# A change to a kernel

A Trainium2 kernel in raw Bass for eight cores. Each change is traced through the code before it is run; then its result is given, and at the end why.

## The inputs

From the reference program:

~~~python
kernel_name = 'mk_conv_attn_hybrid_d4_conv_nchw256_r4_e91ed0'
~~~

The reference program's inputs, by name, type and shape, before any split over the cores:

~~~text
x: float32 [4, 64, 32, 32]
L0_conv_ln1_w: float32 [2, 64]
L0_conv_ln1_b: float32 [2, 64]
L0_conv_in_proj_w: float32 [2, 256, 64]
L0_conv_conv_w: float32 [2, 128, 1, 3, 3]
L0_conv_conv_b: float32 [2, 128]
L0_conv_x_proj_w: float32 [2, 4, 36, 128]
L0_conv_dt_proj_w: float32 [2, 4, 128, 4]
L0_conv_dt_proj_b: float32 [2, 4, 128]
L0_conv_A_log: float32 [2, 512, 16]
L0_conv_Ds: float32 [2, 512]
L0_conv_out_norm_w: float32 [2, 128]
L0_conv_out_norm_b: float32 [2, 128]
L0_conv_out_proj_w: float32 [2, 64, 128]
L1_conv_w_reduce: float32 [16, 64]
L1_conv_b_reduce: float32 [16]
L1_conv_w_span: float32 [144, 16]
L1_conv_b_span: float32 [144]
L2_attn_Wh: float32 [64, 16]
L2_attn_bh: float32 [16]
L2_attn_Wl: float32 [64, 16]
L2_attn_bl: float32 [16]
L2_attn_Wg: float32 [64, 64]
L2_attn_bg: float32 [64]
L2_ffn_Wr: float32 [64, 8]
L2_ffn_br: float32 [8]
L2_ffn_ln_g: float32 [8, 64]
L2_ffn_ln_b: float32 [8, 64]
L2_ffn_W1: float32 [8, 64, 256]
L2_ffn_b1: float32 [8, 256]
L2_ffn_W2: float32 [8, 256, 64]
L2_ffn_b2: float32 [8, 64]
L3_attn_Wq: float32 [64, 32]
L3_attn_Wv: float32 [64, 32]
L3_attn_Vw: float32 [32]
L3_ffn_gate_w: float32 [16, 64]
L3_ffn_lattice_weights: float32 [16, 64, 64]
L3_ffn_out_w: float32 [64, 64]
L3_ffn_out_b: float32 [64]
L3_ffn_ln_g: float32 [64]
L3_ffn_ln_b: float32 [64]
~~~

## The kernel

This version passes the check below. Parts that the changes do not touch are left out, as marked.

~~~python
from contextlib import ExitStack
import concourse.bass as bass
from concourse import mybir
F32 = mybir.dt.float32
BF16 = mybir.dt.bfloat16
F32R = mybir.dt.float32r
ACT = mybir.ActivationFunctionType
ALU = mybir.AluOpType
AX = mybir.AxisListType
CORES, B, C, HW = 8, 4, 64, 32
SHARERS = CORES // B
L = HW * HW
# ... lines 13 to 16 left out
LAYERS, DI, NS, KD, R = 2, 128, 16, 4, 4
DH = DI // 2
MS = NS // 2
PAIRS = KD * MS
UNITS = 2 * PAIRS
ORDER = (0, 2, 1, 3)
TAPS, PE_TAPS, ACT_TAPS = 9, 3, 3
# ... lines 24 to 60 left out
    at, out = 0, {}
    for name, rows, cols, row0 in spec:
# ... lines 63 to 91 left out
        self.sem, self.per = sem, per
    def at(self, turn=0, j=None):
        return turn * self.per + (self.per if j is None else j)
def program(nc, x, entry_w, layer_w, shared_w, pick_w, select_w, out):
    ctx = ExitStack()
    with ctx:
        def sb(name, shape, dt=F32):
            return ctx.enter_context(nc.sbuf_tensor(name, shape, dt))
        def pb(name):
            return ctx.enter_context(nc.psum_tensor(name, [128, L], F32))
        def flag(name, per=1):
            return Flag(ctx.enter_context(nc.semaphore(name)), per)
        EW = [sb(f"entry_weights_{i}", [128, ENTRY_COLS]) for i in range(LAYERS)]
        LW = [sb(f"layer_weights_{i}", [128, LAYER_COLS]) for i in range(LAYERS)]
        SW = sb("shared_weights", [128, SHARED_COLS])
        pick = sb("pick", [3 * 32, E3, 128], BF16)
        pick_bc = sb("pick_bc", [128, 2 * MS, 128], F32R)
        bc_rows = sb("bc_rows", [C, L])
        bc_store = nc.dram_tensor("bc_store", (LAYERS, 2, 4 * NS, L), F32, kind="Internal").ap()
        b_turned = sb("b_turned", [128, 2, TB * 2 * NS])
        def lw(layer, name, a=0, n=None):
            at, rows, cols, row0 = (ENTRY if name in ENTRY else LAYER)[name]
            table = (EW if name in ENTRY else LW)[layer]
            return table[row0:row0 + rows, at + a:at + (cols if n is None else a + n)]
# ... lines 116 to 122 stand in the diff
        conv_sum = ysum = sb("ysum", [DI, L])
        u_row = sb("u_row", [DI, L])
        u_col = sb("u_col", [DI, L])
        fourth = sb("fourth", [128, 4, L])
        parts = sb("parts", [128, 2, L], F32R)
        W_dt = sb("W_dt", [DI, LAYERS, KD * DI])
        soft, delta = sb("soft", [DI, 4, L]), sb("delta", [DI, KD, L])
        lqhk = sb("lqhk", [128, 2, L])
        step_low, step_high = lqhk, delta
        du_high, du_low = soft[:, 0:2, :], soft[:, 2:4, :]
        pick_in = delta[:, 0:2, :].rearrange("p a b -> p (a b)")
        A_exp = sb("A_exp", [DI, LAYERS, KD * NS])
        A_neg = sb("A_neg", [DI, LAYERS, KD * NS])
        D_sum = sb("D_sum", [DI, LAYERS])
        in_w = sb("in_w", [128, LAYERS, 2 * DI])
        zeros = sb("zeros", [128, DH])
        in_bias = sb("in_bias", [DI, LAYERS, 2])
        join_w = sb("join_w", [DI, LAYERS, 128])
        nrm_buf = sb("nrm", [DI, L])
# ... lines 142 to 149 left out
        halves = [slice(h * HALF, (h + 1) * HALF) for h in range(2)]
# ... lines 151 to 154 left out
        next_sq, next_rs = b_all[:, 0, :], b_all[:, 1, :]
        next_nrm = u_col[:]
        bias_z = u_row
        own = slice(0, C), slice(C, 128)
# ... lines 159 to 188 left out
        P_y, P_b, P_c, P_m = pb("P_y"), pb("P_b"), pb("P_c"), pb("P_m")
# ... lines 190 to 206 left out
        def image(ap):
            return ap.rearrange("p (a b) -> p a b", b=HW)
# ... lines 209 to 212 left out
        def take_bias(copy, t, P):
            return copy(in_bias[:, t, :], P[:, HALF:HALF + 2])
        def take_prepared(copy, t, P):
            copy(join_w[:, t, :], P[:, HALF + 128:HALF + 256])
            return copy(W_dt[:, t, :], P[:, 0:KD * DI])
        def pair_keys(k, s):
            return SHARERS * (128 * k + 16 * (PAIR_STEPS - s))
        def take_query(copy, a):
            rows = slice(32 * a, 32 * a + 32)
            return copy(query4[rows], P_m[rows, 0:2 * MINE].rearrange("p (g a) -> p a g", a=4)[:, a, :])
        def pair_columns(k, s, q):
            c = 32 * k + 4 * (PAIR_STEPS - 1 - s) + q
            return slice(c, c + 1)
        x_in, early_in, first_in, pick_arrived = (flag(n, 16) for n in ("x_in", "early_in", "first_in", "pick_arrived"))
        layer_in, late_in = [flag(f"layer_in_{t}", 32) for t in range(LAYERS)], flag("late_in", 32)
        cleared = flag("cleared", 5)
        ZEROS, PADDED, FRAME, ONES, WEIGHTS = range(1, 6)
        rate_exp, rate_out, last_half = map(flag, ("rate_exp", "rate_out", "last_half"))
        skip_sum = flag("skip_sum", 2)
        in_folded, prep_mm, prep_out = ([flag(f"{n}_{t}") for t in range(LAYERS)] for n in (
# ... lines 233 to 239 stand in the diff
        conv_mm, u_ready, col_ready = flag("conv_mm", 2), flag("u_ready", 2), flag("col_ready")
        pick_out = flag("pick_out")
        proj_mm, part_row, part_col = flag("proj_mm", 2), flag("part_row"), flag("part_col")
        dt_mm, soft_in, soft_last = flag("dt_mm", KD + 1), flag("soft_in", KD - 2), flag("soft_last")
        part_two = flag("part_two", 2)
# ... lines 245 to 275 left out
            if j in SHARED_PAIRS:
                return shared_half.sem, nth_shared(t, j)
            return pool_multiplied.sem, nth_pair(pair)
        def nth_shared(t, j):
            return shared_half.at(t, SHARED_PAIRS.index(j) + 1)
# ... lines 281 to 287 stand in the diff
            rs = flag("norm_rs", 4)
            def __init__(self, turn, pieces):
                self.turn, self.pieces = turn, pieces
                self.banks = [slice(h * HALF, h * HALF + p.stop - p.start) for h, p in enumerate(pieces)]
        n_attn, n_ffn, n_expert, n_add = (Norm(turn, quarters) for turn in range(4))
# ... lines 293 to 299 left out
        NEGATED, FRAMED, _, FRAMED_ALL, HID_OUT = range(1, 6)
        tap_mm, tap_out, tap_pair, tap_sum = (flag(n, m) for n, m in (
            ("tap_mm", TAPS), ("tap_out", TAPS), ("tap_pair", TAP_PAIRS), ("tap_sum", TAPS - TAP_PAIRS)))
# ... lines 303 to 332 left out
        add_out = flag("add_out")
        lattice_mm, lattice_out, dup_out, wl_mm, mix_out, lat_mm, h3_out, last_out, y_ready = (flag(n, m) for n, m in (
            ("lattice_mm", 1), ("lattice_out", 1), ("dup_out", 1), ("wl_mm", E3 // 2), ("mix_out", E3 // 2),
            ("lat_mm", E3 // 2), ("h3_out", 2), ("last_out", 2), ("y_ready", 2)))
        weight_banks = [P[:, c:c + 2 * MINE] for c in (0, HALF) for P in (P_b, P_c)]
# ... lines 338 to 344 stand in the diff
            sp.dma_start(LW[0][:], layer_w[0]).then_inc(layer_in[0].sem, 16)
            sp.dma_start(pick_in, pick_w).then_inc(pick_arrived.sem, 16)
            sp.dma_start(EW[1][:], entry_w[1]).then_inc(layer_in[1].sem, 16)
            sp.dma_start(LW[1][:], layer_w[1]).then_inc(layer_in[1].sem, 16)
            sp.dma_start(pick[:], select_w).then_inc(late_in.sem, 16)
            sp.dma_start(SW[:, SCAN_COLS:], shared_w[:, SCAN_COLS:]).then_inc(late_in.sem, 16)
            lower, upper = slice(0, DH), slice(DH, DI)
            for t in range(LAYERS):
                def store_rows(c):
                    sp.wait_ge(bc_copied.sem, bc_copied.at(t, c + 1))
                    sp.dma_start(bc_store[t, c], bc_rows[:]).then_inc(bc_written.sem, 16)
                def load_rows(i):
                    load, (kind, j) = t * LOADS + i, ROW_LOADS[i]
                    kk, m = divmod(j, MS)
                    if (kind, j) in (("B", 1), ("B", 2 * MS + 1)):
                        sp.wait_ge(bc_written.sem, bc_written.at(t, 16 * (kk // 2 + 1)))
                    if load >= 3:
                        sp.wait_ge(*used(load - 3))
                    for q, rows in enumerate((lower, upper)):
                        row = bc_store[t, kk // 2, 2 * NS * (kind == "C") + NS * (kk % 2) + q * MS + m, :]
                        sp.dma_start(slots[load % 3][rows], row.unsqueeze(0).broadcast_to([DH, L])).then_inc(
                            slot_in[load % 3].sem, 16)
                def spread_steps(kk):
                    g, i = t * KD + kk, kk % 2
                    sp.wait_ge(delta_out.sem, delta_out.at(t, kk + 2))
                    if g >= 2:
                        sp.wait_ge(exp_out.sem, (g - 1) * 2 * MS)
                    for rows in (lower, upper):
                        sp.dma_start(step_low[rows, i, :], delta[lower, kk, :]).then_inc(low_step.sem, 16)
                def spread_du(kk):
                    g, i = t * KD + kk, kk % 2
                    sp.wait_ge(du_pool.sem, du_pool.at(t, kk))
                    if g >= 2:
                        sp.wait_ge(drive_out.sem, (g - 1) * MS)
                    for rows in (lower, upper):
                        sp.dma_start(du_low[rows, i, :], du_high[lower, i, :]).then_inc(low_du.sem, 16)
                def upper_steps(kk):
                    sp.wait_ge(*spread(t, kk, 0))
                    sp.dma_start(step_high[lower, kk, :], delta[upper, kk, :]).then_inc(high_step.sem, 16)
                def upper_du(kk):
                    sp.wait_ge(*spread(t, kk, 0, of_du=True))
                    sp.wait_ge(du_mm.sem, du_mm.at(t, kk + 2))
                    sp.dma_start(du_high[lower, kk % 2, :], du_high[upper, kk % 2, :]).then_inc(high_du.sem, 16)
# ... lines 388 to 402 left out
            sp.wait_ge(plain_wT.sem, plain_wT.at())
            sp.dma_start(gate_store, wT[96:96 + E2]).then_inc(gates_written.sem, 16)
            sp.wait_ge(gates_written.sem, gates_written.at())
            for e in range(SPREAD, E2):
                row = gate_store[e:e + 1, :].broadcast_to([128, L])
                sp.dma_start(gate_rows[e - SPREAD], row).then_inc(gate_row[e - SPREAD].sem, 16)
            sp.wait_ge(y_ready.sem, y_ready.at())
            sp.dma_start(out, result[:]).then_inc(stored.sem, 16)
            sp.wait_ge(stored.sem, 16)
        @block.gpsimd
# ... lines 413 to 421 stand in the diff
                        if i > 1:
# ... lines 423 to 428 stand in the diff
                    if g >= 2:
                        pool.wait_ge(drive_out.sem, (g - 1) * MS)
                    nc.gpsimd.tensor_tensor(du_high[:, kk % 2, :], delta[:, kk, :], (u_row if kk < 2 else u_col)[:],
                                            ALU.mult).then_inc(du_pool.sem, 1)
                def drive(j, dh):
# ... lines 434 to 442 left out
                    nc.gpsimd.tensor_tensor(drives_of[dh], (du_high if dh else du_low)[:, kk % 2, :],
                                            slots[load % 3], ALU.mult).then_inc(drive_out.sem, 1)
                def half_times_c(j):
# ... lines 446 to 448 left out
                    nc.gpsimd.tensor_tensor(place(pair, 1), place(pair, 1), slots[load % 3],
                                            ALU.mult).then_inc(shared_half.sem, 1)
# ... lines 451 to 511 left out
            for i in range(TAP_PAIRS):
                pool.wait_ge(tap_out.sem, 2 * i + 2)
                a, b = tapped[2 * i:2 * i + 2]
                nc.gpsimd.tensor_tensor(a, a, b, ALU.add).then_inc(tap_pair.sem, 1)
# ... lines 516 to 530 left out
        def _(act):
# ... lines 532 to 537 left out
            def inverse_root(var, root, turn, eps, P, rs, pieces, banks):
                for h, part in enumerate(pieces):
                    act.wait_ge(var.sem, var.at(turn, h + 1))
                    nc.scalar.activation(rs[:, part], P[:, banks[h]], ACT.Ln, bias=sw(eps)).then_inc(root.sem, 1)
                    act.wait_ge(root.sem, root.at(turn, 2 * h + 1))
                    nc.scalar.activation(rs[:, part], rs[:, part], ACT.Exp, scale=-0.5).then_inc(root.sem, 1)
            def rates(t):
                act.wait_ge(layer_in[t].sem, layer_in[t].at())
                nc.scalar.activation(A_exp[:, t, :], lw(t, "A_log"), ACT.Exp).then_inc(rate_exp.sem, 1)
            nc.scalar.preload_act_table_set("natural_log_exp_and_others")
            for t in range(LAYERS):
                square(ln_cen, ln_sq, t, P_b, next_sq, halves, halves)
# ... lines 550 to 585 stand in the diff
                    nc.scalar.activation(delta[:, kk, :], (P_y, P_c)[kk % 2][:], ACT.Identity,
                                         bias=lw(t, "dt_b", ORDER[kk], 1)).then_inc(soft_in.sem, 1)
                if t:
                    act.wait_ge(high_step.sem, high_step.at(t - 1))
                else:
                    act.wait_ge(pick_out.sem, 1)
                for h, part in enumerate(halves):
                    act.wait_ge(dt_mm.sem, dt_mm.at(t, h + 1))
                    nc.scalar.activation(delta[:, 0, part], P_m[:, part], ACT.Softplus,
                                         bias=lw(t, "dt_b", ORDER[0], 1)).then_inc(delta_out.sem, 1)
                nc.scalar.preload_act_table_set("natural_log_exp_and_others")
                def softplus_of(kk):
                    nc.scalar.preload_act_table_set("softplus")
# ... lines 599 to 603 left out
                    nc.scalar.preload_act_table_set("natural_log_exp_and_others")
                act.wait_ge(proj_mm.sem, proj_mm.at(t, 1))
                nc.scalar.copy(parts[0:64, 0, :], P_b[0:64]).then_inc(part_row.sem, 1)
                def take_b(c):
                    act.wait_ge(b_mm.sem, b_mm.at(t, c + 1))
                    nc.scalar.copy(b_turned[:, c, :], P_c[:, 0:TB * 2 * NS]).then_inc(b_out.sem, 1)
# ... lines 610 to 645 left out
                nc.scalar.copy(du_turned, image(P_y[:])).then_inc(du_act.sem, 1)
# ... lines 647 to 656 left out
                nc.scalar.copy(parts[0:64, 1, :], P_y[0:64]).then_inc(part_col.sem, 1)
                act.wait_ge(bc_written.sem, bc_written.at(t, 16))
                act.wait_ge(part_two.sem, part_two.at(t, 1))
                nc.scalar.copy(bc_rows[:], P_y[64:128]).then_inc(bc_copied.sem, 1)
                for j in TURNED[1:]:
# ... lines 662 to 666 left out
                    if more and turns:
                        act.wait_ge(du_mm.sem, du_mm.at(t, kk + 3))
                        nc.scalar.copy(du_turned, image(P_c[:])).then_inc(du_act.sem, 1)
# ... lines 670 to 684 left out
                    if j == 2 * MS:
                        act.wait_ge(summed.sem, 2 * (first + 2 * MS))
                        nc.scalar.copy(ysum[:], P_y[:]).then_inc(y_out.sem, 1)
# ... lines 688 to 691 left out
                    if j == 4:
                        act.wait_ge(late_in.sem, late_in.at())
                        act.wait_ge(skip_sum.sem, skip_sum.at(t, 1))
                        nc.scalar.activation(skips, sw("ident"), ACT.Identity,
                                             scale=D_sum[:, t:t + 1]).then_inc(skip_sum.sem, 1)
                    if j == 2 * MS + 4 and t + 1 < LAYERS:
                        rates(t + 1)
                    if j == 3 * MS:
                        act.wait_ge(y_out.sem, y_out.at(t, 1))
                        nc.scalar.activation(bias_z[:], zgate[:], ACT.Identity, scale=lw(t, "on_b")).then_inc(bz_out.sem, 1)
# ... lines 702 to 710 left out
            def top_turn_act(f):
                for h in range(2):
                    act.wait_ge(f.tr.sem, f.tr.at(f.turn, h + 1))
                    nc.scalar.copy(wT_parts[:, f.pieces[h]], P_m[0:96, f.banks[h]]).then_inc(f.wT.sem, 1)
            def exp_act(b):
                N = pair_keys(BLOCKS[b], 0)
                act.wait_ge(sc_dve.sem, sc_dve.at(0, 5 * b + 3))
                nc.scalar.activation(score[:, b % 2, 0:N], (P_y, P_b)[b % 2][:, 0:N], ACT.Exp,
                                     bias=col[:, 1, b:b + 1], accum_out=col[:, 2, b:b + 1]).then_inc(sc_exp.sem, 1)
            def turned_act(b):
# ... lines 721 to 724 left out
                nc.scalar.copy(probT[:, 0:N], P_c[:, 0:N]).then_inc(sc_T.sem, 1)
            act.wait_ge(late_in.sem, late_in.at())
            for i, rows in enumerate(own):
                act.wait_ge(ln_cen.sem, ln_cen.at(LAYERS, i + 1))
# ... lines 729 to 734 left out
            nc.scalar.activation(col[:, 3, 0:1], P_b[:, 0:1], ACT.Ln, bias=sw("eps5")).then_inc(group_act.sem, 1)
# ... lines 736 to 738 left out
            nc.scalar.activation(hid, P_m[:, 0:HALF], ACT.Relu).then_inc(group_act.sem, 1)
            norm_act(n_attn, "eps5")
            for j, (to, P, bias) in enumerate(((hk, P_b, "bh"), (lq, P_m, "bl"))):
                act.wait_ge(lh_mm.sem, j + 1)
                nc.scalar.activation(to, P[:], ACT.Identity, bias=sw(bias)).then_inc(lh_out.sem, 1)
            def exp_turned(n):
# ... lines 745 to 747 left out
                nc.scalar.copy(expd_T[:, n % 2, :], P_m[:]).then_inc(s_T.sem, 1)
            def denominators(h):
                act.wait_ge(av_mm.sem, av_mm.at(0, (h + 1) * TB // 2))
                nc.scalar.activation(rs[own[0], halves[h]], P_y[own[1], halves[h]], ACT.Ln).then_inc(den.sem, 1)
# ... lines 752 to 754 left out
            for n in range(TB):
                act.wait_ge(s_neg.sem, s_neg.at(0, n + 1))
                nc.scalar.activation(expd[:, n % 2, :], (P_b, P_c)[n % 2][:], ACT.Exp,
                                     bias=col[:, 1, n:n + 1]).then_inc(s_exp.sem, 1)
# ... lines 759 to 768 left out
            for h, rows in enumerate(own):
                nc.scalar.copy(x_parts[rows, h, :], normed2[rows]).then_inc(x_one.sem, 1)
# ... lines 771 to 773 left out
            for e in range(E2):
                for h, part in enumerate(halves):
# ... lines 776 to 778 left out
                    for r in range(2):
                        nc.scalar.activation(hidden[:, 2 * (e % 2) + r, part], (P_b, P_c)[r][:, part], ACT.Gelu,
                                             bias=b1g[:, 2 * e + r:2 * e + r + 1]).then_inc(up_gelu.sem, 1)
            norm_act(n_add, "eps5")
            nc.scalar.preload_act_table_set("exp_and_others")
            def value_act(i):
                act.wait_ge(pair_in.sem, V_TWO if i else V_ONE)
                nc.scalar.copy(value4[:, halves[i]], P_b[:, halves[i]]).then_inc(v4_out.sem, 1)
# ... lines 787 to 791 left out
            for b, k in enumerate(BLOCKS):
                for s in range(PAIR_STEPS):
                    g, N = PAIR_STEPS * b + s, pair_keys(k, s)
                    if g == 0:
# ... lines 796 to 798 left out
                        for q in range(4):
                            last = nc.scalar.activation(sums[0][:, q, 0:N], value4[:, 0:N], ACT.Tanh,
                                                        bias=query4[:, pair_columns(k, s, q)])
# ... lines 802 to 808 left out
                    if g == 2:
                        act.wait_ge(pair_in.sem, V_TOKENS)
                        nc.scalar.copy(u_col[:, 0:HALF], P_c[:, 0:HALF]).then_inc(vt_out.sem, 1)
# ... lines 812 to 819 left out
            for i, rows in enumerate(own):
                for half_rows in own:
                    last = nc.scalar.copy(twice[half_rows, i * MINE:(i + 1) * MINE], normed_mine[rows])
# ... lines 823 to 827 left out
        def _(dve):
            for t in range(LAYERS):
                if t == 0:
                    dve.wait_ge(first_in.sem, 16)
                    for j, name in enumerate(("in_x", "in_z")):
                        last = nc.vector.tensor_scalar(in_w[:, t, j * DI:(j + 1) * DI], lw(t, name), lw(t, "ln1_w"),
                                                       None, ALU.mult)
# ... lines 835 to 849 stand in the diff
                    if step:
                        dve.wait_ge(conv_tap.sem, conv_tap.at(t, conv_place(h, step - 1)))
# ... lines 852 to 861 stand in the diff
                        shifted, w = padded[:, r0:r0 + HW // 2, dx:dx + HW], lw(t, "conv_w", tap, 1)
                        if tap + 1 == TAPS:
                            dve.wait_ge(conv_mm.sem, conv_mm.at(t, h + 1))
                            total = image(P_b[:, part])
                        if step == 0:
                            ins = nc.vector.tensor_scalar(total, shifted, w, None, ALU.mult)
# ... lines 868 to 873 stand in the diff
                dve.wait_ge(rate_exp.sem, rate_exp.at(t))
                nc.vector.tensor_scalar(A_neg[:, t, :], A_exp[:, t, :], -1.0, None, ALU.mult).then_inc(rate_out.sem, 1)
                if t:
                    dve.wait_ge(drive_out.sem, drive_out.at(t - 1))
                for h, part in enumerate(halves):
                    dve.wait_ge(delta_out.sem, delta_out.at(t, h + 1))
                    nc.vector.tensor_tensor(du_high[:, 0, part], delta[:, 0, part], u_row[:, part],
                                            ALU.mult).then_inc(du_dve.sem, 1)
# ... lines 882 to 885 left out
                nc.vector.tensor_copy(bc_rows[:], P_b[64:128]).then_inc(bc_copied.sem, 1)
# ... lines 887 to 899 left out
                def scan(back, pair, dh):
# ... lines 901 to 910 left out
                    nc.vector.tensor_tensor_scan(
                        place(pair, dh)[:, back], decay[:, back], drive[:, back], 0.0,
                        ALU.mult, ALU.add).then_inc(scanned.sem, 1)
# ... lines 914 to 919 left out
                for j in TURNED:
# ... lines 921 to 924 left out
                    if j == 0:
                        dve.wait_ge(dt_mm.sem, dt_mm.at(t))
                        nc.vector.tensor_scalar(delta[:, KD - 1, :], P_c[:], lw(t, "dt_b", ORDER[KD - 1], 1), None,
                                                ALU.add).then_inc(soft_last.sem, 1)
# ... lines 929 to 937 left out
                for h, part in enumerate(halves):
                    nc.vector.tensor_tensor(image(ysum[:, part]), image(ysum[:, part]),
                                            turned(P_y[:])[:, h * HW // 2:(h + 1) * HW // 2],
                                            ALU.add).then_inc(y_out.sem, 1)
                dve.wait_ge(z_gate.sem, z_gate.at(t))
                for h, part in enumerate(halves):
                    dve.wait_ge(on_sq.sem, on_sq.at(t, h + 1))
                    nc.vector.scalar_tensor_tensor(nrm[:, part], P_m[:, part], lw(t, "on_w"), zgate[:, part],
                                                   ALU.mult, ALU.mult).then_inc(on_out.sem, 1)
                for h, part in enumerate(halves):
                    dve.wait_ge(on_out.sem, on_out.at(t, h + 1))
                    dve.wait_ge(on_rs.sem, on_rs.at(t, 2 * h + 2))
                    nc.vector.tensor_tensor(nrm[:, part], nrm[:, part], rs[:, part], ALU.mult).then_inc(on_out.sem, 1)
            def norm_piece(f, out, h):
                part = f.pieces[h]
                dve.wait_ge(f.rs.sem, f.rs.at(f.turn, 2 * h + 2))
                nc.vector.tensor_tensor(out[:, part], P_m[:, f.banks[h]], rs[:, part], ALU.mult).then_inc(f.out.sem, 1)
# ... lines 955 to 961 left out
            def top_choose(f, n, bias, take):
                def step(j, ins):
                    ins.then_inc(f.dve.sem, 1)
# ... lines 965 to 986 left out
            def top_weights(f, n):
                def step(j, ins):
                    ins.then_inc(f.dve.sem, 1)
# ... lines 990 to 1009 left out
            def max_dve(b):
# ... lines 1011 to 1013 left out
                nc.vector.tensor_tensor(masked, masked, sw("causal"), ALU.add).then_inc(sc_dve.sem, 1)
                dve.wait_ge(sc_dve.sem, sc_dve.at(0, base + 1))
                nc.vector.tensor_reduce(col[:, 0, b:b + 1], P[:, 0:N], AX.X, ALU.max).then_inc(sc_dve.sem, 1)
                dve.wait_ge(sc_dve.sem, sc_dve.at(0, base + 2))
                nc.vector.tensor_scalar(col[:, 1, b:b + 1], col[:, 0, b:b + 1], -1.0, None, ALU.mult).then_inc(sc_dve.sem, 1)
# ... lines 1019 to 1067 left out
            for i, part in enumerate(halves):
                if i:
                    nc.vector.memset(g_one[:, :, own[1]], 1.0).then_inc(g_out.sem, 1)
                    dve.wait_ge(g_mm.sem, g_mm.at())
                    nc.vector.tensor_tensor(g_one[:, :, own[0]], P_c[:, 0:TB * C].rearrange("p (t c) -> p t c", t=TB),
                                            sw("bg").unsqueeze(1).broadcast_to([128, TB, C]), ALU.add).then_inc(g_out.sem, 1)
                for rows in (slice(32, 64), slice(96, 128)):
                    nc.vector.scalar_tensor_tensor(lq[rows, part], P_m[rows, part], sw("bl")[rows], lq[rows, part],
                                                   ALU.add, ALU.subtract).then_inc(lh_two.sem, 1)
            for n in range(TB):
                dve.wait_ge(s_mm.sem, s_mm.at(0, n + 1))
                nc.vector.tensor_reduce(col[:, 0, n:n + 1], (P_b, P_c)[n % 2][:], AX.X, ALU.max).then_inc(s_max.sem, 1)
                dve.wait_ge(s_max.sem, s_max.at(0, n + 1))
                nc.vector.tensor_scalar(col[:, 1, n:n + 1], col[:, 0, n:n + 1], -1.0, None, ALU.mult).then_inc(s_neg.sem, 1)
                if n == 1:
                    dve.wait_ge(fold_mm.sem, 1)
                    nc.vector.tensor_tensor(b1g[:], P_y[:, FOLDED:FOLDED + 2 * E2], sw("b1"), ALU.add).then_inc(folded.sem, 1)
                if n == 0:
                    dve.wait_ge(n_attn.out.sem, n_attn.out.at(n_attn.turn))
                    nc.vector.tensor_tensor(X[:], X[:], normed, ALU.add).then_inc(skip_out.sem, 1)
            dve.wait_ge(skip_out.sem, skip_out.at())
            for h, part in enumerate(halves):
                rows = own[h]
                dve.wait_ge(den.sem, den.at(0, 2 * h + 2))
                nc.vector.tensor_tensor(sq[rows, part], P_y[own[0], part], rs[own[0], part],
                                        ALU.mult).then_inc(attn_out.sem, 1)
                dve.wait_ge(attn_out.sem, attn_out.at(0, 2 * h + 1))
                nc.vector.tensor_tensor(X[rows], X[rows], sq[rows, part], ALU.add).then_inc(attn_out.sem, 1)
# ... lines 1096 to 1104 left out
            for h, part in enumerate(halves):
                dve.wait_ge(top_expert.tr.sem, h + 1)
                nc.vector.tensor_copy(wT[96:96 + E2, part], P_m[96:96 + E2, part]).then_inc(plain_wT.sem, 1)
            for e in range(E2):
                for h, part in enumerate(halves):
# ... lines 1110 to 1117 left out
                    nc.vector.tensor_tensor(
                        gated[e % 2][:, :, part], hidden[:, 2 * (e % 2):2 * (e % 2) + 2, part],
                        weights[:, part].unsqueeze(1).broadcast_to([128, 2, HALF]), ALU.mult).then_inc(gate_out.sem, 1)
            for h, part in enumerate(halves):
                dve.wait_ge(down_mm.sem, down_mm.at(0, 2 * E2 - 1 + h))
                for j, hidden_rows in enumerate(own):
                    if j:
                        dve.wait_ge(ffn_out.sem, ffn_out.at(0, 2 * h + 1))
                    nc.vector.tensor_tensor(X[own[h]], X[own[h]], P_y[hidden_rows, part],
                                            ALU.add).then_inc(ffn_out.sem, 1)
# ... lines 1128 to 1136 left out
            for b, k in enumerate(BLOCKS):
                for s in range(PAIR_STEPS):
# ... lines 1139 to 1155 left out
                    if b == 1 and s == 5:
                        dve.wait_ge(lattice_mm.sem, 1)
                        nc.vector.tensor_copy(sw("lattice"), P_c[:, HALF:2 * HALF]).then_inc(lattice_out.sem, 1)
# ... lines 1159 to 1164 left out
            nc.vector.tensor_tensor(X_mine[:], X_mine[:], P_m[:, 0:MINE], ALU.add).then_inc(add_out.sem, 1)
# ... lines 1166 to 1169 left out
            for j in range(E3 // 2):
# ... lines 1171 to 1173 left out
                nc.vector.tensor_tensor(mixed[j // 2 % 2][:, j % 2, 0:2 * MINE], twice, weight_banks[j % 4],
                                        ALU.mult).then_inc(mix_out.sem, 1)
            dve.wait_ge(lat_mm.sem, lat_mm.at())
            for part in n_last.pieces:
                nc.vector.scalar_tensor_tensor(h3[:, part], P_y[:, part], sw("out_b"), normed_mine[:, part], ALU.add,
                                               ALU.add).then_inc(h3_out.sem, 1)
            for h, part in enumerate(n_last.pieces):
                dve.wait_ge(n_last.rs.sem, n_last.rs.at(n_last.turn, 2 * h + 2))
                nc.vector.scalar_tensor_tensor(nrm[:, part], P_m[:, n_last.banks[h]], sw("g3"), rs[:, part], ALU.mult,
                                               ALU.mult).then_inc(last_out.sem, 1)
                dve.wait_ge(last_out.sem, last_out.at(0, h + 1))
                nc.vector.scalar_tensor_tensor(result[:, part], nrm[:, part], sw("b3"), X_mine[:, part], ALU.add,
                                               ALU.add).then_inc(y_ready.sem, 1)
        @block.tensor
        def _(pe):
            def half(out, lhsT, rhs, part, start=True, stop=True):
                return nc.tensor.matmul(out[:, part], lhsT, rhs[:, part], start=start, stop=stop)
            def product(out, lhsT, rhs, start=True, stop=True):
                for part in halves:
                    last = half(out, lhsT, rhs, part, start, stop)
                return last
            def keep_warm(n, P=P_y):
                for _ in range(n):
                    nc.tensor.matmul(P[:, HALF:HALF + 256], sw("center128"), SW[:, 0:256], start=True, stop=True)
            def prepare_bias(t, P):
                for j, name in enumerate(("in_x", "in_z")):
                    last = nc.tensor.matmul(P[:, HALF + j:HALF + j + 1], lw(t, name), lw(t, "ln1_b"), start=True, stop=True)
                last.then_inc(prep_mm[t].sem, 1)
            def prepare_bias(t, P):
                for j, name in enumerate(("in_x", "in_z")):
                    last = nc.tensor.matmul(P[:, HALF + j:HALF + j + 1], lw(t, name), lw(t, "ln1_b"), start=True, stop=True)
                last.then_inc(prep_mm[t].sem, 1)
            def prepare(t, P):
                pe.wait_ge(layer_in[t].sem, layer_in[t].at())
                for k in range(KD):
                    nc.tensor.matmul(P[:, k * DI:(k + 1) * DI], lw(t, "dt_down", k * DI, DI), lw(t, "dt_up", k * DI, DI),
                                     start=True, stop=True)
                nc.tensor.matmul(P[:, HALF + 128:HALF + 256], lw(t, "out"), sw("same_center"),
                                 start=True, stop=True).then_inc(prep_mm[t].sem, 1)
# ... lines 1213 to 1217 left out
            for t in range(LAYERS):
                if t == 0:
                    pe.wait_ge(cleared.sem, PADDED)
                    for _ in range(3):
                        nc.tensor.matmul(P_c[0:DH, 0:HALF], zeros[:], padded[:, 1:1 + HW // 2, 1:1 + HW], start=True, stop=True)
# ... lines 1223 to 1245 stand in the diff
                        r0 = dy + h * HW // 2
                        last = nc.tensor.matmul(
                            P_b[:, halves[h]], lw(t, "conv", tap * DI, DI),
# ... lines 1249 to 1254 stand in the diff
                                    (u_row if kk < 2 else u_col)[:], part)
                    return last
                def project_turned():
                    for b in range(TB):
                        last = nc.tensor.matmul(P_c[:, b * 2 * NS:(b + 1) * 2 * NS], u_row[:, b * 128:b * 128 + 128],
                                                lw(t, "xproj", 64, 2 * NS), start=True, stop=True)
                    last.then_inc(b_mm.sem, 1)
                def turn_rows():
                    for b in range(TB):
                        last = nc.tensor.transpose(P_c[:, b * 2 * NS:(b + 1) * 2 * NS],
# ... lines 1265 to 1269 left out
                        last = nc.tensor.transpose(P[:, b * 128:b * 128 + 128],
                                                   du_high[:, kk % 2, b * 128:b * 128 + 128], sw("ident"))
                    last.then_inc(du_mm.sem, 1)
                def turn_drive(pair, dh):
                    for b in range(TB):
# ... lines 1275 to 1291 stand in the diff
                    pe.wait_ge(late_in.sem, late_in.at())
                for h in range(2):
                    pe.wait_ge(du_dve.sem, du_dve.at(t, h + 1))
                    turn_du(0, P_y, range(h * TB // 2, (h + 1) * TB // 2))
                pe.wait_ge(b_out.sem, b_out.at(t, 1))
                time_steps(1, halves[:1])
                pe.wait_ge(pick_out.sem, 1)
                def spread_c(pair):
                    kk, m = divmod(pair - t * PAIRS, MS)
                    product(P_c, pick_bc[0:64, MS * (kk % 2) + m, :], parts[0:64, kk // 2, :]).then_inc(c_mm.sem, 1)
                def add_up(pair, h):
                    j = pair - t * PAIRS
                    for dh in range(2):
                        last = half(P_y[dh * DH:dh * DH + DH], sw("fold"), place(pair, dh), halves[h],
# ... lines 1306 to 1310 left out
                def add_skipped(h):
                    pe.wait_ge(skip_sum.sem, skip_sum.at(t))
                    half(P_y, skips, u_row[:], halves[h], start=False, stop=False)
                def join(weights, src, part, start=False, stop=False):
                    return half(P_b, weights, src, part, start, stop)
# ... lines 1316 to 1331 left out
                product(P_y, lw(t, "xproj", 128, 128), u_col[:]).then_inc(proj_mm.sem, 1)
# ... lines 1333 to 1335 left out
                for j in TURNED:
# ... lines 1337 to 1367 left out
                        pe.wait_ge(part_two.sem, part_two.at(t))
                    spread_c(pair + 3)
                    if j in SKIP_PAIRS:
                        add_skipped(SKIP_PAIRS.index(j))
                    elif j + 2 != 2 * MS:
# ... lines 1373 to 1382 stand in the diff
                    add_up(end - 2, h)
                pe.wait_ge(last_half.sem, t + 1)
                pe.wait_ge(multiplied.sem, nth_unit(2 * end - 2))
                add_up(end - 1, 0)
                pe.wait_ge(multiplied.sem, nth_unit(2 * end - 1))
                add_up(end - 1, 1)
                for h, part in enumerate(halves):
                    pe.wait_ge(y_out.sem, y_out.at(t, h + 2))
                    half(P_m, sw("center128"), ysum[:], part).then_inc(on_cen.sem, 1)
                for h, part in enumerate(halves):
                    pe.wait_ge(on_sq.sem, on_sq.at(t, h + 1))
                    half(P_c, sw("mean128"), sq, part).then_inc(on_var.sem, 1)
                if t + 1 == LAYERS:
                    fold_bias(0, 7)
                for h, part in enumerate(halves):
                    pe.wait_ge(on_out.sem, on_out.at(t, h + 3))
                    join(join_w[:, t, :], nrm, part, stop=True).then_inc(ln_cen.sem, 1)
            def norm_pe(f, src, ready, first, step=1, turn=0, warm=0, bank=P_y):
                keep_warm(warm, bank)
# ... lines 1402 to 1435 left out
            nc.tensor.matmul(P_b[:, 0:1], sw("group"), col[:, 2, 0:1], start=True, stop=True).then_inc(group_mm.sem, 1)
# ... lines 1437 to 1443 left out
            def kernel_map(tap):
                if tap >= 4:
                    pe.wait_ge(tap_out.sem, tap_out.at(0, tap - 3))
                nc.tensor.matmul(tap_banks[tap % 4], span_parts[:, tap * 128:tap * 128 + 128], hid,
                                 start=True, stop=True).then_inc(tap_mm.sem, 1)
            def sum_taps(i, ready):
                pe.wait_ge(*ready)
                nc.tensor.matmul(P_y[:, 0:HALF], sw("ident"), tapped[i], start=i == 0,
                                 stop=i == TAPS - 1).then_inc(tap_sum.sem, 1)
# ... lines 1453 to 1467 left out
            def scores(n):
# ... lines 1469 to 1474 left out
                product((P_b, P_c)[n % 2], lq[:, n * 128:n * 128 + 128], hk).then_inc(s_mm.sem, 1)
# ... lines 1476 to 1516 left out
            def spread_e(e, h):
# ... lines 1518 to 1522 left out
                half(P_m, pick[:, e, :], wT_parts, halves[h]).then_inc(w_mm.sem, 1)
# ... lines 1524 to 1581 left out
            for b, k in enumerate(BLOCKS):
                P = (P_y, P_b)[b % 2]
# ... lines 1584 to 1638 left out
    for name, part in parts.items():
        at, rows, n, row0 = table[name]
# ... lines 1641 to 1668 left out
    rows = lambda a: np.broadcast_to(np.reshape(a, (1, -1)), (128, np.size(a)))
# ... lines 1670 to 1707 left out
def kernel(**inputs):
# ... lines 1709 to 1718 left out
    for part in range(2):
# ... lines 1720 to 1733 left out
    ins = [nc.dram_tensor("in_" + name, a.shape, mybir.dt.from_np(a.dtype), kind="ExternalInput").ap()
# ... lines 1735 to 1742 left out
~~~

## The check

Each version is built for the chip and then run in the instruction-level simulator with its race detector on. The run must end, and the outputs must be finite and agree with the reference within bounds. A version can fail by a data race, a semaphore race, a deadlock, NaN or inf, wrong values, a read of memory that it has not written, or a refusal by the build. The simulator fills memory that was never written with NaN and refuses most reads of bytes that still belong to an earlier tile. The race detector takes semaphore waits and drains, with what follows from them, as order. Queue order serves between TensorE's matmuls and transposes, except in the row-tile case below; on another engine it does not order a compute instruction's write after an earlier compute instruction's read, whatever the distance. It also counts as data races, when nothing orders them, two engines on one PSUM bank and 32-partition quadrant, reads included; two matmuls from different row tiles of one tiling mode into one bank and quadrant; and two Pool instructions in which different Q7 cores both read or both write the same 16 partitions, the cores being counted from each operand's start partition. A wait on an engine's compute instruction covers its earlier compute instructions. Most reads of SBUF or PSUM bytes last written under another tensor's name are refused, padding included.

## Change 1, to the kernel above

~~~diff
--- before.py
+++ after.py
@@ -116,7 +116,8 @@
         def sw(name, a=0, n=None):
             at, rows, cols, row0 = SHARED[name]
             return SW[row0:row0 + rows, at + a:at + (cols if n is None else a + n)]
-        xs = sb("xs", [C, L])
+        xs = sb("xs", [128, L])
+        x_rows = xs[0:C]
         X = sb("X", [128, HALF])
         padded = sb("padded", [DI, PADW, PADW])
         zgate = sb("zgate", [DI, L])
@@ -233,7 +234,7 @@
             "in_folded", "prep_mm", "prep_out"))
         ln_cen, ln_sq, ln_var, ln_rs, ln_out = (flag("ln_" + n, m) for n, m in (
             ("cen", 2), ("sq", 2), ("var", 2), ("rs", 4), ("out", 2)))
-        z_mm, z_gate, bz_out = map(flag, ("z_mm", "z_gate", "bz_out"))
+        z_mm, z_gate, bz_out = flag("z_mm", 2), flag("z_gate", 2), flag("bz_out")
         x_mm, pad_full = flag("x_mm", 2), flag("pad_full", 2)
         conv_tap = flag("conv_tap", 2 * CONV_STEPS)
         act_tap, pool_tap = flag("act_tap", 2 * ACT_TAPS), flag("pool_tap", 2 * (ACT_TAPS - 1))
@@ -281,7 +282,7 @@
         y_out = flag("y_out", 3)
         on_cen, on_sq, on_var, on_rs, on_out = (flag("on_" + n, m) for n, m in (
             ("cen", 2), ("sq", 2), ("var", 2), ("rs", 4), ("out", 4)))
-        x_out = flag("x_out")
+        x_out, z_in = flag("x_out", 2), flag("z_in", 2)
         stored = flag("stored", 16)
         class Norm:
             cen, sq, var, out = (flag("norm_" + n, 2) for n in ("cen", "sq", "var", "out"))
@@ -338,7 +339,7 @@
         block = ctx.enter_context(nc.Block())
         @block.sync
         def _(sp):
-            sp.dma_start(xs[:], x).then_inc(x_in.sem, 16)
+            sp.dma_start(x_rows, x).then_inc(x_in.sem, 16)
             sp.dma_start(SW[:, 0:SCAN_COLS], shared_w[:, 0:SCAN_COLS]).then_inc(early_in.sem, 16)
             sp.dma_start(EW[0][:, 0:FIRST_COLS], entry_w[0, :, 0:FIRST_COLS]).then_inc(first_in.sem, 16)
             sp.dma_start(EW[0][:, FIRST_COLS:], entry_w[0, :, FIRST_COLS:]).then_inc(layer_in[0].sem, 16)
@@ -413,9 +414,12 @@
         def _(pool):
             nc.gpsimd.memset(zeros[:], 0.0).then_inc(cleared.sem, 1)
             nc.gpsimd.memset(padded[:], 0.0).then_inc(cleared.sem, 1)
-            pool.wait_ge(pick_arrived.sem, 16)
-            nc.gpsimd.tensor_copy(pick_bc[:].rearrange("p a b -> p (a b)"), pick_in).then_inc(pick_out.sem, 1)
             for t in range(LAYERS):
+                for h, part in enumerate(halves):
+                    pool.wait_ge(x_out.sem, x_out.at(t, h + 1))
+                    pool.wait_ge(ln_rs.sem, ln_rs.at(t, 2 * h + 2))
+                    nc.gpsimd.tensor_tensor(next_nrm[:, part], xs[:, part], next_rs[:, part],
+                                            ALU.mult).then_inc(z_in.sem, 1)
                 for h, part in enumerate(halves):
                     for i in range(1, ACT_TAPS):
                         pool.wait_ge(act_tap.sem, act_tap.at(t, h * ACT_TAPS + i + 1))
@@ -423,6 +427,9 @@
                             pool.wait_ge(pool_tap.sem, pool_tap.at(t, h * (ACT_TAPS - 1) + i - 1))
                         nc.gpsimd.tensor_tensor(pool_sum[:, part], scaled_taps[h * ACT_TAPS] if i == 1 else pool_sum[:, part],
                                                 scaled_taps[h * ACT_TAPS + i], ALU.add).then_inc(pool_tap.sem, 1)
+                if t == 0:
+                    pool.wait_ge(pick_arrived.sem, 16)
+                    nc.gpsimd.tensor_copy(pick_bc[:].rearrange("p a b -> p (a b)"), pick_in).then_inc(pick_out.sem, 1)
                 def delta_u(kk):
                     g = t * KD + kk
                     pool.wait_ge(delta_out.sem, delta_out.at(t, kk + 2))
@@ -550,36 +557,39 @@
                 inverse_root(ln_var, ln_rs, t, "eps6", P_c, next_rs, halves, halves)
                 if t == 0:
                     rates(0)
-                nc.scalar.preload_act_table_set("silu_and_others")
                 act.wait_ge(prep_out[t].sem, 1)
                 for h, part in enumerate(halves):
-                    act.wait_ge(x_mm.sem, x_mm.at(t, h + 1))
+                    act.wait_ge(ln_out.sem, ln_out.at(t, h + 1))
                     r0 = 1 + h * HW // 2
-                    nc.scalar.activation(padded[:, r0:r0 + HW // 2, 1:1 + HW], image(P_c[:, part]), ACT.Identity,
+                    nc.scalar.activation(padded[:, r0:r0 + HW // 2, 1:1 + HW], image(P_m[:, part]), ACT.Identity,
                                          bias=in_bias[:, t, 0:1]).then_inc(pad_full.sem, 1)
                 for h in range(2):
                     act.wait_ge(pad_full.sem, pad_full.at(t, h + 1))
                     for i in range(ACT_TAPS):
+                        if h * ACT_TAPS + i == 2:
+                            act.wait_ge(z_in.sem, z_in.at(t))
                         dy, dx = divmod(PE_TAPS + i, 3)
                         r0 = dy + h * HW // 2
                         nc.scalar.activation(image(scaled_taps[h * ACT_TAPS + i]),
                                              padded[:, r0:r0 + HW // 2, dx:dx + HW], ACT.Identity,
                                              scale=lw(t, "conv_w", PE_TAPS + i, 1)).then_inc(act_tap.sem, 1)
-                act.wait_ge(z_mm.sem, z_mm.at(t))
-                nc.scalar.activation(zgate[:], P_m[:], ACT.Silu, bias=in_bias[:, t, 1:2]).then_inc(z_gate.sem, 1)
+                if t == 0:
+                    act.wait_ge(prep_mm[t].sem, 2)
+                    take_prepared(nc.scalar.copy, t, P_y).then_inc(prep_out[t].sem, 1)
+                nc.scalar.preload_act_table_set("silu_and_others")
                 if t == 0:
                     act.wait_ge(layer_in[1].sem, layer_in[1].at())
                     for j, name in enumerate(("in_x", "in_z")):
                         last = nc.scalar.activation(in_w[:, 1, j * DI:(j + 1) * DI], lw(1, name), ACT.Identity,
                                                     scale=lw(1, "ln1_w"))
                     last.then_inc(in_folded[1].sem, 1)
-                    act.wait_ge(prep_mm[1].sem, 2)
-                    take_bias(nc.scalar.copy, 1, P_y).then_inc(prep_out[1].sem, 1)
-                    take_prepared(nc.scalar.copy, 1, P_y).then_inc(prep_out[1].sem, 1)
                 for h, part in enumerate(halves):
                     act.wait_ge(conv_tap.sem, conv_tap.at(t, conv_place(h, CONV_STEPS - 1)))
-                    nc.scalar.activation(u_row[:, part], conv_sum[:, part], ACT.Silu,
+                    nc.scalar.activation(u_row[:, part], P_b[:, part], ACT.Silu,
                                          bias=lw(t, "conv_b")).then_inc(u_ready.sem, 1)
+                    act.wait_ge(z_mm.sem, z_mm.at(t, h + 1))
+                    nc.scalar.activation(zgate[:, part], P_c[:, part], ACT.Silu,
+                                         bias=in_bias[:, t, 1:2]).then_inc(z_gate.sem, 1)
                 nc.scalar.preload_act_table_set("softplus")
                 def take_step(kk):
                     act.wait_ge(dt_mm.sem, dt_mm.at(t, kk + 2))
@@ -835,15 +845,15 @@
                     last.then_inc(in_folded[t].sem, 1)
                     dve.wait_ge(prep_mm[t].sem, 1)
                     take_bias(nc.vector.tensor_copy, t, P_y).then_inc(prep_out[t].sem, 1)
-                for h, part in enumerate(halves):
+                rows = own[1] if t == 0 else slice(0, 128)
+                for h, part in enumerate(halves):
+                    dve.wait_ge(ln_sq.sem, ln_sq.at(t, h + 1))
+                    nc.vector.tensor_copy(xs[rows, part], P_b[rows, part]).then_inc(x_out.sem, 1)
+                nc.vector.tensor_reduce(D_sum[:, t:t + 1], lw(t, "Ds"), AX.X, ALU.add).then_inc(skip_sum.sem, 1)
+                for h, part in enumerate(halves):
+                    dve.wait_ge(x_mm.sem, x_mm.at(t, h + 1))
                     dve.wait_ge(ln_rs.sem, ln_rs.at(t, 2 * h + 2))
-                    nc.vector.tensor_tensor(next_nrm[:, part], P_b[:, part], next_rs[:, part], ALU.mult).then_inc(ln_out.sem, 1)
-                if t == 0:
-                    dve.wait_ge(prep_mm[t].sem, 2)
-                    take_prepared(nc.vector.tensor_copy, t, P_y).then_inc(prep_out[t].sem, 1)
-                else:
-                    nc.vector.tensor_copy(xs[:], P_b[0:C]).then_inc(x_out.sem, 1)
-                nc.vector.tensor_reduce(D_sum[:, t:t + 1], lw(t, "Ds"), AX.X, ALU.add).then_inc(skip_sum.sem, 1)
+                    nc.vector.tensor_tensor(P_m[:, part], P_m[:, part], next_rs[:, part], ALU.mult).then_inc(ln_out.sem, 1)
                 for h, step in CONV_ORDER:
                     part, tap = halves[h], PE_TAPS + ACT_TAPS + step
                     total = image(conv_sum[:, part])
@@ -852,10 +862,10 @@
                     else:
                         dve.wait_ge(pad_full.sem, pad_full.at(t))
                     if tap == TAPS:
+                        ins = nc.vector.tensor_tensor(P_b[:, part], P_b[:, part], conv_sum[:, part], ALU.add)
+                    elif tap > TAPS:
                         dve.wait_ge(pool_tap.sem, pool_tap.at(t, (h + 1) * (ACT_TAPS - 1)))
                         ins = nc.vector.tensor_tensor(P_b[:, part], P_b[:, part], pool_sum[:, part], ALU.add)
-                    elif tap > TAPS:
-                        ins = nc.vector.tensor_tensor(conv_sum[:, part], conv_sum[:, part], P_b[:, part], ALU.add)
                     else:
                         dy, dx = divmod(tap, 3)
                         r0 = dy + h * HW // 2
@@ -868,6 +878,10 @@
                         else:
                             ins = nc.vector.scalar_tensor_tensor(total, shifted, w, total, ALU.mult, ALU.add)
                     ins.then_inc(conv_tap.sem, 1)
+                if t == 0:
+                    dve.wait_ge(prep_mm[1].sem, 2)
+                    take_bias(nc.vector.tensor_copy, 1, P_y).then_inc(prep_out[1].sem, 1)
+                    take_prepared(nc.vector.tensor_copy, 1, P_y).then_inc(prep_out[1].sem, 1)
                 dve.wait_ge(u_ready.sem, u_ready.at(t))
                 dve.wait_ge(z_mm.sem, z_mm.at(t))
                 nc.vector.tensor_copy(image(u_col[:]), turned(u_row[:])).then_inc(col_ready.sem, 1)
@@ -1223,23 +1237,19 @@
                     pe.wait_ge(x_in.sem, 16)
                     pe.wait_ge(early_in.sem, 16)
                     for part in halves:
-                        half(P_b, sw("same_center"), xs, part).then_inc(ln_cen.sem, 1)
+                        half(P_b, sw("same_center"), x_rows, part).then_inc(ln_cen.sem, 1)
                     pe.wait_ge(first_in.sem, 16)
                     prepare_bias(t, P_y)
                 for h, part in enumerate(halves):
                     pe.wait_ge(ln_sq.sem, ln_sq.at(t, h + 1))
                     half(P_c, sw("mean_upper"), next_sq, part).then_inc(ln_var.sem, 1)
-                keep_warm(2, P_m)
                 pe.wait_ge(in_folded[t].sem, 1)
                 for h, part in enumerate(halves):
-                    pe.wait_ge(ln_out.sem, ln_out.at(t, h + 1))
-                    half(P_c, in_w[:, t, 0:DI], next_nrm, part).then_inc(x_mm.sem, 1)
+                    pe.wait_ge(x_out.sem, x_out.at(t, h + 1))
+                    half(P_m, in_w[:, t, 0:DI], xs, part).then_inc(x_mm.sem, 1)
                 if t == 0:
                     prepare(t, P_y)
-                product(P_m, in_w[:, t, DI:2 * DI], next_nrm).then_inc(z_mm.sem, 1)
                 pe.wait_ge(pad_full.sem, pad_full.at(t))
-                if t:
-                    pe.wait_ge(x_out.sem, t)
                 for h in range(2):
                     for tap in range(PE_TAPS):
                         dy, dx = divmod(tap, 3)
@@ -1249,6 +1259,14 @@
                             padded[:, r0:r0 + HW // 2, dx:dx + HW],
                             start=tap == 0, stop=tap == PE_TAPS - 1)
                     last.then_inc(conv_mm.sem, 1)
+                if t == 0:
+                    pe.wait_ge(prep_out[0].sem, 2)
+                    pe.wait_ge(layer_in[1].sem, layer_in[1].at())
+                    prepare_bias(1, P_y)
+                    prepare(1, P_y)
+                for h, part in enumerate(halves):
+                    pe.wait_ge(z_in.sem, z_in.at(t, h + 1))
+                    half(P_c, in_w[:, t, DI:2 * DI], next_nrm, part).then_inc(z_mm.sem, 1)
                 def time_steps(kk, parts=halves):
                     for part in parts:
                         last = half((P_y, P_c)[kk % 2], W_dt[:, t, ORDER[kk] * DI:(ORDER[kk] + 1) * DI],
@@ -1275,17 +1293,11 @@
                         last = nc.tensor.transpose((P_m, P_b)[dh][:, b * 128:b * 128 + 128],
                                                    turned_drive[:, dh, b * 128:b * 128 + 128], sw("ident"))
                     last.then_inc(drive_turned.sem, 1)
-                if t == 0:
-                    pe.wait_ge(prep_out[0].sem, 2)
-                    pe.wait_ge(layer_in[1].sem, layer_in[1].at())
-                    prepare_bias(1, P_y)
-                    prepare(1, P_y)
-                keep_warm(4, P_c)
-                pe.wait_ge(z_gate.sem, z_gate.at(t))
                 for h, part in enumerate(halves):
                     pe.wait_ge(u_ready.sem, u_ready.at(t, h + 1))
                     half(P_m, W_dt[:, t, ORDER[0] * DI:(ORDER[0] + 1) * DI], u_row[:], part).then_inc(dt_mm.sem, 1)
                 product(P_b, lw(t, "xproj", 0, 128), u_row[:]).then_inc(proj_mm.sem, 1)
+                pe.wait_ge(z_gate.sem, z_gate.at(t))
                 project_turned()
                 if t == 0:
                     pe.wait_ge(prep_out[1].sem, 2)
@@ -1373,10 +1385,8 @@
                         hold_pace()
                 pe.wait_ge(scanned.sem, 2 * end - 2)
                 pe.wait_ge(bz_out.sem, bz_out.at(t))
-                if t:
-                    pe.wait_ge(x_out.sem, t)
                 for part in halves:
-                    join(sw("same_center"), xs, part, start=True)
+                    join(sw("same_center"), x_rows, part, start=True)
                     join(join_w[:, t, :], bias_z, part)
                 pe.wait_ge(pool_multiplied.sem, nth_pair(end - 2))
                 for h in range(2):
~~~

### Trace

1. The diff, in order.
- `xs` grows from [C, L] to [128, L]; `x_rows` is its rows 0:64.
- `z_mm`, `z_gate` and `x_out` become two per layer, and `z_in` is new, also two.
- The SP load targets `x_rows`.
- Pool: `next_nrm = xs * next_rs` raises `z_in`; the `pick_bc` copy moves behind the pool taps.
- ACT: pads from `P_m`, waits `z_in` before scaled tap 2, takes `take_prepared` for layer 0, and reads `P_b` for u and `P_c` halves for z.
- DVE: copies `P_b` to `xs`, reduces `Ds` earlier, scales `P_m` in place, swaps the last two conv steps, and takes layer 1's preparation.
- PE: x goes to `P_m` from `xs`, z to `P_c`, preparation of layer 1 moves up, and warm-up matmuls and some waits go.

2. Space and operands. A 64-row tensor already reserves its bytes on all partitions, so `xs` stays 4096 bytes per partition. The Pool product has three SBUF operands. `P_m * next_rs` and `P_b + conv_sum` each have one PSUM input and an fp32 PSUM output, legal by the Trainium skill's PSUM page. These close.

3. Who writes `xs` before its reads? Layer 0: DMA writes rows 0:64, and PE waits `x_in` ≥ 16. DVE writes rows 64:128 of half h after `ln_sq` h+1, then raises `x_out`. PE's `x_mm` waits `x_out` 1, then 2. Pool waits `x_out` h+1 and `ln_rs` 2h+2; the latter descends from `ln_var`, issued by PE after its `x_in` wait. All 128 rows are written. Layer 1: `x_out` targets are 3 and 4, and DVE writes all rows. The last layer-0 reader is PE's `join(sw("same_center"), x_rows, ...)`, which precedes the `ln_cen` that feeds `ln_sq`. That closes the overwrite. Pool's layer-0 read is covered by ACT's `z_in` wait before its later `ln_sq`.

4. `P_b` banks. DVE reads half 0 after ACT squared half 0, while ACT may square half 1, another bank. Conv matmuls wait `pad_full`, which follows `ln_out`, which follows both DVE copies. No collision.

5. `P_m`. PE writes half h, DVE scales it after `x_mm` h+1, ACT reads after `ln_out` h+1. DVE on half 0 beside PE on half 1 is two banks. PE's next write is the dt matmul after `u_ready`, far behind ACT's padding. Closed.

6. `P_c` and z. Pool's wait on `ln_rs` 2h+2 implies ACT's Ln read of `P_c` half h is done, so PE's z write after `z_in` h+1 is safe. ACT reads after `z_mm` h+1. The z wait now stands between `product(P_b, ...)` and `project_turned()`, the first next writer of `P_c`; `z_gate.at(t)` is 2 for layer 0 and 4 for layer 1. `u_col` is overwritten by DVE only after `z_mm.at(t)`. Closed.

7. Could ACT's scaled taps overwrite `next_rs` before Pool reads it? The `scaled_taps` placement is left out. The new wait comes at tap 2 with value 2(t+1), after both Pool products; where taps 0 and 1 lie is not printed. Nothing printed contradicts it.

8. Conv steps, h = 0. Steps 0 and 1 (taps 6, 7) build `conv_sum`; step 2 (tap 8) waits `conv_mm` and adds into `P_b`; step 3 adds `conv_sum`; step 4 waits `pool_tap` 2 and adds `pool_sum`. Each step waits on the previous through `conv_tap`. ACT reads `P_b` after step 4. The sum is the same nine taps, and PE writes `P_b` next only after both `u_ready` counts.

9. Preparation. `prep_out[0]` gets 1 from DVE's bias and 1 from ACT's prepared copy. ACT's own wait of 1 can be met only by DVE, since ACT's increment lies behind it. PE waits 2 before rewriting `P_y`. PE's prepare of layer 0 follows its `x_out` waits, behind DVE's bias read. For layer 1, DVE waits `prep_mm[1]` ≥ 2, then raises 2; PE needs nothing from DVE beyond earlier progress there. No cycle: ACT's copy needs `z_in`, Pool needs `x_out` and `ln_rs`, and those need only early work.

10. `pick_bc`: its source shares bytes with `delta[:, 0:2]`. ACT's `pick_out` wait before writing `delta[:, 0]` remains, as does PE's. Pool reaches the copy after taps that wait only on ACT and on Pool's own earlier taps. Closed.

11. Removed waits on DVE. The old layer-0 branch was `dve.wait_ge(prep_mm[t].sem, 2)`, and PE's `prepare` begins with `pe.wait_ge(layer_in[t].sem, ...)`. So the old `tensor_reduce(D_sum, lw(t, "Ds"), ...)` stood behind the arrival of all layer-0 weights. Does anything still hold it? DVE's waits in front of it at t = 0 are now `first_in` 16, `prep_mm[0]` 1 and `ln_sq` 1 and 2. `prep_mm[0]` 1 comes from `prepare_bias`, issued after `x_in`, `early_in` and `first_in`. `ln_sq` comes from ACT squares behind `ln_cen`; ACT's `layer_in[0]` wait sits in `rates(0)`, after `inverse_root`, later than both squares. `x_mm` and `ln_rs` waits come after the reduce.

12. Which DMA brings `Ds`? `first_in` covers only `EW[0][:, 0:FIRST_COLS]`. The remaining entry columns and all of `LW[0]` raise `layer_in[0]` to 32. The table layout is left out, so a place inside the first columns cannot be excluded. The first load's visible users are `in_x`, `in_z`, `ln1_w` and `ln1_b`; `Ds` belongs to the scan's skip term. If it is in either later load, DVE reads bytes a DMA may be writing, with only a DMA completion semaphore able to order them, as the Trainium skill's DMA page states. Other weight reads fare better: DVE's `conv_w` follows `pad_full`, behind ACT's `rates(0)` wait.

13. Weighing. The conv, bank and z paths close. The one access left without a printed ordering line is the layer-0 `Ds` reduce, whose former cover was the removed `prep_mm` ≥ 2 wait. Layer 1 is covered: DVE has waited `prep_mm[1]` ≥ 2 by then. The forecast is a data race between the layer-0 weight DMA and DVE's `Ds` read, uncertain only through the hidden column layout.

Verdict before the run: it fails with a data race (chance of passing: 33 in 100).

### Result

The version failed with a data race.

~~~text
RaceCondition: Single-core race (core 0)
READ(layer_weights_0) without proper synchronization with prior op WRITE(layer_weights_0) that updates layer_in_0 to 32, but this READ only waited on layer_in_0 >= 0. The prior op is SDMA packets on HWDGE queue of SP (qSPDynamicHW) engines 0,1,2,3,4,5,6,7,8,9,10,11,12,13,14,15 (#4 on engine 0).
Prior Instruction I-56 :  SP DMACopy out=[dt.float32@layer_weights_0_set:[[212, 128], [1, 212]]] in=[dt.float32@in_layer_w_set:[[212, 128], [1, 212]]] queue=qSPDynamicHW mode=Copy oob_is_err=True cce_op=AluOpType.bypass single_packet=False ant_dge_precooked=True  update:S[layer_in_0]+=16
Current Instruction I-2197 : DVE TensorReduce out=[dt.float32@D_sum_set:[[2, 128], [1, 1]]] in=[dt.float32@layer_weights_0_set+78:[[212, 128], [1, 4]]] op=AluOpType.add axis=AxisListType.X  update:S[skip_sum]++1
~~~

## Trying a fix

Steps 11 and 12 of the trace found this. I-2197 is the `D_sum` reduce, reading `layer_weights_0_set+78`; I-56 is the `LW[0]` load, raising `layer_in_0` to 32. DVE had waited on `layer_in_0` >= 0, so a wait for 32 must stand before the reduce.

~~~diff
--- before.py
+++ after.py
@@ -850,4 +850,5 @@
                     dve.wait_ge(ln_sq.sem, ln_sq.at(t, h + 1))
                     nc.vector.tensor_copy(xs[rows, part], P_b[rows, part]).then_inc(x_out.sem, 1)
+                dve.wait_ge(layer_in[t].sem, layer_in[t].at())
                 nc.vector.tensor_reduce(D_sum[:, t:t + 1], lw(t, "Ds"), AX.X, ALU.add).then_inc(skip_sum.sem, 1)
                 for h, part in enumerate(halves):
~~~

`layer_in[t].at()` is 32, the full count of both loads of that layer, so the reduce follows the write of `Ds`. Those loads wait on nothing that DVE produces, so no cycle arises, and both `x_out` increments already stand before the wait. In layer 1 the count is already there. What remains is a second fault behind the first, chiefly the hidden places of `scaled_taps` and `b_all`; the printed bank and buffer orders close. Chance of passing: 83 in 100.

The patched version passed the check.

The run confirms that a DVE wait for `layer_in[0]` at 32 cures the race; it was not run on a chip. The count also covers the rest of `EW[0]`. "both loads of that layer" leaves out a third for layer 0, the first columns, on `first_in`. DVE's scaling of `P_m` in layer 0 gives up its chance to start before those loads land. The reduce stays where the change put it.

## Why change 1 failed

The deciding rule agrees with the Trainium skill's DMA page: only the full completion increment shows that the data has landed. Before the change, that order reached DVE through PE's `prepare`, at the `prep_mm` wait.

On a chip nothing holds the reduce until the load lands, so `D_sum` can be summed from stale bytes; whether it is on a given run is timing (not run).

The trace in hindsight. The forecast was right, and by the right cause. Step 11 decided it.

Step 12 left open where `Ds` lies, since the table layout is left out, and the message settled that. Step 7 rested on the unprinted `scaled_taps` placement; the patched version keeps the `z_in` wait at tap 2, and its pass shows no fault there in the simulator. The waits and bank claims closed in steps 3 to 10 were not contradicted.

To carry over. When a change moves a read of DMA-loaded weights earlier or removes a wait in front of it, trace from that read back to the load's own completion count; a wait on another engine's flag may have been its only cover.
